# A change to a kernel

A Trainium2 kernel in raw Bass. Each change is traced through the code before it is run; then its result is given, and at the end why.

## The inputs

From the reference program:

~~~python
kernel_name = 'mk_adaln_d1_jaxref_r4_b4c9d0'
~~~

The reference program's inputs, by name, type and shape:

~~~text
L0_attn_x: float32 [1, 4096, 256]
L0_attn_Wq: float32 [256, 256]
L0_attn_bq: float32 [256]
L0_attn_Wk: float32 [256, 256]
L0_attn_bk: float32 [256]
L0_attn_Wv: float32 [256, 256]
L0_attn_bv: float32 [256]
L0_attn_Wo: float32 [256, 256]
L0_attn_bo: float32 [256]
L0_ffn_gate_w: float32 [256, 8]
L0_ffn_gate_b: float32 [8]
L0_ffn_W1: float32 [8, 256, 1024]
L0_ffn_b1: float32 [8, 1024]
L0_ffn_W2: float32 [8, 1024, 256]
L0_ffn_b2: float32 [8, 256]
L0_c: float32 [1, 256]
L0_wmod: float32 [256, 1536]
~~~

## The kernel

This version passes the check below. Parts that the changes do not touch are left out, as marked.

~~~python
from contextlib import ExitStack
import concourse.bass as bass
from concourse import mybir
ALU = mybir.AluOpType
ACT = mybir.ActivationFunctionType
AX = mybir.AxisListType
F32 = mybir.dt.float32
F32R = mybir.dt.float32r
BF16 = mybir.dt.bfloat16
U32 = mybir.dt.uint32
I32 = mybir.dt.int32
P = 128
S = 4096
D = 256
KD = D // P
H = 16
HD = D // H
GH = 4
G = H // GH
NT = S // P
C = 512
NC = S // C
CB = C // P
TERMS = 6
ROWS = TERMS * HD
STACK = ROWS + 3
PARTS = 3 * HD
E = 8
FF = 1024 // P
TILES = (2 * S + E * (P - 1)) // P
# ... lines 31 to 39 left out
LOADS = 4
K_TERM = [0, 0, 0, 1, 1, 2]
Q_TERM = [0, 1, 2, 0, 1, 0]
# ... lines 43 to 51 left out
def load_stack(eng, to, parts, order, heads, tokens, done, rows=STACK):
    for row, of, n in stack_runs(order, rows):
        eng.dma_start(to[row:row + n], parts[of:of + n, heads, tokens]).then_inc(done, 16)
class Tally:
    def __init__(self, sem, base=0):
        self.sem, self.base, self.n = sem, base, 0
# ... lines 58 to 62 left out
def attention_inputs(nc, dram, keep):
    with ExitStack() as ctx:
        def sb(name, shape, dt):
            return ctx.enter_context(nc.sbuf_tensor(name, shape, dt))
        def psum(name, shape, dt):
            return ctx.enter_context(nc.psum_tensor(name, shape, dt))
        def sem(name):
            return ctx.enter_context(nc.semaphore(name))
        ident, gates, v, mod_cols = keep["ident"], keep["gates"], keep["v"], keep["mod_cols"]
# ... lines 72 to 116 left out
        x_in = [sem(f"x_in_{n}") for n in range(LOADS)]
# ... lines 118 to 130 left out
        turned = sem("turned")
# ... lines 132 to 198 left out
        def _(act):
# ... lines 200 to 213 left out
            nc.scalar.copy(mod_raw[:], ps_turn[:, 0, 0:8]).then_inc(act_step, 1)
            nc.scalar.copy(gate_raw[:], ps_k[:, 0, :].rearrange("p (a d) -> p a d", a=2)).then_inc(act_step, 1)
            act.wait_ge(var_ready, 1)
            nc.scalar.activation(std[:], var[:], ACT.Sqrt, bias=eps[:, 0:1]).then_inc(std_ready, 1)
# ... lines 218 to 220 left out
            def normalise(c):
                u = c % 2
                if c >= 2:
                    act.wait_ge(turned, c - 1)
                for j in range(CB):
                    t = c * CB + j
                    nc.scalar.activation(xn[:, u, j, :], x[:, t, :], ACT.Identity, scale=rstd[:, t:t + 1],
                                         bias=shift[:, t:t + 1]).then_inc(xn_ready, 1)
            def modulate(c):
                u = c % 2
                if c >= 2:
                    act.wait_ge(v_ready, c - 1)
                act.wait_ge(turned, c + 1)
                for k in range(KD):
                    nc.scalar.activation(hT_high[:, u, k, :], ps_turn[:, k, :], ACT.Identity,
                                         scale=mod_cols[:, 2 + k:3 + k],
                                         bias=mod_cols[:, k:k + 1]).then_inc(high_ready, 1)
                for k in range(KD):
                    nc.scalar.activation(hT[:, u, k, :], ps_turn[:, k, :], ACT.Identity,
                                         scale=mod_cols[:, 2 + k:3 + k],
                                         bias=mod_cols[:, k:k + 1]).then_inc(h_ready, 1)
            def keep_one(c, n, full, ps, scale, bias):
# ... lines 243 to 245 left out
                for m in range(KD):
                    nc.scalar.activation(full[:, m, :], ps[:, m, :], ACT.Identity, scale=scale,
                                         bias=bias[:, m:m + 1]).then_inc(kq_kept, 1)
# ... lines 249 to 259 left out
        def _(pe):
# ... lines 261 to 276 left out
            def turn(c):
# ... lines 278 to 285 left out
                last.then_inc(turned, 1)
            def project(c, n_out, w_high, w_low, ps):
# ... lines 288 to 291 left out
                for m in range(KD):
                    cols = slice(m * P, (m + 1) * P)
# ... lines 294 to 318 left out
        def _(dve):
# ... lines 320 to 326 left out
            nc.vector.tensor_tensor(silu[:, 3, :], silu[:, 2, :], ccol[:], ALU.mult).then_inc(silu_ready, 1)
            dve.wait_ge(silu_ready, 1)
            dve.wait_ge(pool_step, 2)
            for k in range(KD):
                nc.vector.tensor_scalar(silu_rows[:, k, :], ones[:], silu[:, 3, k:k + 1], None,
                                        ALU.mult).then_inc(rows_ready, 1)
            for n in range(LOADS):
                dve.wait_ge(x_in[n], 16)
                with dve.Fori(n * NT // LOADS, (n + 1) * NT // LOADS) as t:
                    nc.vector.bn_stats(stats[:, bass.ds(t, 1), :].rearrange("p a s -> p (a s)"),
                                       x[:, bass.ds(t, 1), :].rearrange("p a d -> p (a d)")).then_inc(stats_ready, 1)
# ... lines 338 to 345 left out
            nc.vector.scalar_tensor_tensor(out=var[:], in0=dev2[:], scalar=0.25, in1=m2d[:], op0=ALU.mult,
                                           op1=ALU.add).then_inc(var_ready, 1)
# ... lines 348 to 350 left out
            nc.vector.scalar_tensor_tensor(out=shift[:], in0=mean2[:], scalar=-0.5, in1=rstd[:], op0=ALU.mult,
                                           op1=ALU.mult).then_inc(norm_ready, 1)
# ... lines 353 to 364 left out
            nc.vector.scalar_tensor_tensor(out=gates[:], in0=gate_sign[:], scalar=-1.0, in1=gate_size[:],
                                           op0=ALU.add, op1=ALU.mult).then_inc(cols_ready, 1)
            dve.wait_ge(w_in, 16 * 6)
            def split(c, n, full, parts, kept):
                u = c % 2
                dve.wait_ge(kq_kept, (2 * c + n + 1) * KD)
                if c >= 2:
                    dve.wait_ge(kept[u], 16 * (c // 2))
# ... lines 373 to 378 left out
                nc.vector.tensor_tensor(parts[:, u, 2], full[:], parts[:, u, 1],
                                        ALU.subtract).then_inc(parts_ready, 1)
            def split_low(c):
# ... lines 382 to 385 left out
                nc.vector.tensor_tensor(hT_low[:, 0], hT[:, u], hT_high[:, u], ALU.subtract).then_inc(low_ready, 1)
            rows = bv_rows[:].rearrange("p (h d) -> p h d", h=H)
            split_low(0)
            for c in range(NC):
# ... lines 390 to 394 left out
                nc.vector.tensor_tensor(v[:, c * CB:(c + 1) * CB, :, 0:HD],
                                        ps_v[:].rearrange("p j (h d) -> p j h d", h=H),
                                        rows.unsqueeze(1).to_broadcast([P, CB, H, HD]),
                                        ALU.add).then_inc(v_kept, 1)
# ... lines 399 to 404 left out
def score_shifts(nc, dram, keep):
    with ExitStack() as ctx:
        def sb(name, shape, dt):
            return ctx.enter_context(nc.sbuf_tensor(name, shape, dt))
        def psum(name, shape, dt):
            return ctx.enter_context(nc.psum_tensor(name, shape, dt))
        def sem(name):
            return ctx.enter_context(nc.semaphore(name))
        ident = keep["ident"]
# ... lines 414 to 418 left out
        SETS = H * NT // P
# ... lines 420 to 435 left out
        rest = sb("sh_rest", [P, SETS, P], F32)
# ... lines 437 to 453 left out
        turned = sem("sh_turned")
# ... lines 455 to 457 left out
        def load(eng, n, name):
            for part in range(TOKEN_PARTS):
                for m in range(KD):
                    of = dram[name][0:HD, m * HH:(m + 1) * HH, part * W:(part + 1) * W]
                    eng.dma_start(high[n][:, m, part * W:(part + 1) * W], of.rearrange("d h s -> h d s")
                                  ).then_inc(high_in[n][part], 16)
# ... lines 464 to 496 left out
        def _(pe):
# ... lines 498 to 518 left out
            nc.tensor.transpose(ps_small[0:H, 0:P], longest[:], ident[:]).then_inc(small_ready, 1)
# ... lines 520 to 526 left out
            ins.then_inc(turned, 1)
            pe.wait_ge(shift_ready, 2)
            nc.tensor.transpose(ps_small[0:1, 2 * P:3 * P], widest[:], ident[:]).then_inc(small_ready, 1)
        @block.vector
        def _(dve):
            dve.wait_ge(high_in[0][0], 16 * KD)
            dve.wait_ge(pool_step, 4)
            for m in range(KD):
                nc.vector.tensor_tensor(first_keys[:, m],
                                        high[0][:, m, 0:FIRST_KEYS].unsqueeze(1).to_broadcast([P, HH, FIRST_KEYS]),
                                        own[:].unsqueeze(2).to_broadcast([P, HH, FIRST_KEYS]),
                                        ALU.mult).then_inc(keys_ready, 1)
# ... lines 539 to 551 left out
            nc.vector.scalar_tensor_tensor(out=bound2[:], in0=ps_norm[1][:], scalar=SLACK * SLACK,
                                           in1=longest[:].unsqueeze(2).to_broadcast([P, H, NT]),
                                           op0=ALU.mult, op1=ALU.mult).then_inc(bound2_ready, 1)
# ... lines 555 to 559 left out
            nc.vector.tensor_scalar(shift[:], width[:], -1.0, None, ALU.mult).then_inc(shift_ready, 1)
# ... lines 561 to 565 left out
            dve.wait_ge(turned, 1)
# ... lines 567 to 570 left out
            nc.vector.tensor_copy(parts[:, 1], rest[:]).then_inc(parts_ready, 1)
            dve.wait_ge(parts_ready, 2)
            nc.vector.tensor_tensor(parts[:, 2], rest[:], parts[:, 1], ALU.subtract).then_inc(parts_ready, 1)
# ... lines 574 to 581 left out
def row_maxima(nc, dram, keep):
    with ExitStack() as ctx:
        def sb(name, shape, dt):
            return ctx.enter_context(nc.sbuf_tensor(name, shape, dt))
        def psum(name, shape, dt):
            return ctx.enter_context(nc.psum_tensor(name, shape, dt))
        def sem(name):
            return ctx.enter_context(nc.semaphore(name))
        ident, ident_bf, mask = keep["ident"], keep["ident_bf"], keep["mask_qk"]
# ... lines 591 to 593 left out
        Q_IN = 16 * len(stack_runs(Q_TERM, ROWS))
        CUT = 5
        k_rows = sb("mx_k_rows", [ROWS, GH, S], BF16)
        q_rows = sb("mx_q_rows", [ROWS, GH, C], BF16)
# ... lines 598 to 605 left out
        q_in = sem("mx_q_in")
        scored = sem("mx_scored")
        reduced = sem("mx_reduced")
        joined = sem("mx_joined")
        turned = sem("mx_turned")
# ... lines 611 to 621 left out
        def _(sp):
            sp.sem_inc(stored, 16)
            needed = sp.value_load(keep["too_wide"][0:1, 0:1], min_val=0, max_val=1)
            with sp.If(needed > 0):
                with sp.Fori(0, G) as g:
                    with sp.Fori(0, NC) as tile:
                        r = g * NC + tile
                        sp.wait_ge(turned, r + 1)
# ... lines 630 to 635 left out
                            to = dram["q_parts"][PARTS + part, bass.ds(g * GH, GH), bass.ds(tile * C, C)]
# ... lines 637 to 640 left out
        def _(pe):
            pe.sem_inc(turned, 1)
            needed = pe.value_load(keep["too_wide"][0:1, 0:1], min_val=0, max_val=1)
            with pe.If(needed > 0):
                with pe.Fori(0, G) as g:
                    def tile_scores(tile, last):
                        base = pe.snap(g * GROUP_UNITS + units_before(tile))
                        r = g * NC + tile
                        pe.wait_ge(q_in, r * Q_IN + Q_IN)
                        pe.wait_ge(k_in, r * K_IN + K_IN)
                        unit = 0
                        for h in range(GH):
                            for j in range(CB):
# ... lines 654 to 663 left out
                                ins.then_inc(scored, 1)
                                unit += 1
                        if not last:
                            for h in range(GH):
# ... lines 668 to 671 left out
                                nc.tensor.matmul(out, ident_bf[:], mask[:], start=False, stop=True).then_inc(scored, 1)
                                unit += 1
                        if not isinstance(tile, int) or tile > 0:
                            with pe.Fori(0, tile) as kc:
                                for u in range(U):
                                    pe.wait_ge(reduced, base + kc * U + (unit + u + 1))
                                    h, j = u // CB, u % CB
                                    nc.tensor.matmul(ps[:, (unit + u) % BANKS, :], q_rows[:, h, j * P:(j + 1) * P],
                                                     k_rows[:, h, bass.ds(kc * C, C)], start=True,
                                                     stop=True).then_inc(scored, 1)
                        pe.wait_ge(joined, g * GROUP_JOINS + joins_before(tile) + tile * 2 + (0 if last else 2))
                        pe.wait_ge(cut, r * CUT + 1)
                        nc.tensor.transpose(ps_turn[:, 0:P], best[:], ident[:]).then_inc(turned, 1)
                    over_tiles(pe, tile_scores)
        @block.vector
        def _(dve):
# ... lines 688 to 690 left out
            with dve.If(needed > 0):
                with dve.Fori(0, G) as g:
                    def tile_maxima(tile, last):
# ... lines 694 to 696 left out
                        dve.wait_ge(turned, r + 1)
                        unit = 0
                        for h in range(GH):
                            for j in range(CB):
                                dve.wait_ge(scored, base + (unit + 1))
# ... lines 702 to 705 left out
                        if not last:
                            for h in range(GH):
                                dve.wait_ge(scored, base + (unit + 1))
# ... lines 709 to 714 left out
                        if not isinstance(tile, int) or tile > 0:
                            with dve.Fori(0, tile) as kc:
                                dve.wait_ge(joined, joins + kc * 2 + (0 if last else 2))
                                for u in range(U):
                                    dve.wait_ge(scored, base + kc * U + (unit + u + 1))
# ... lines 720 to 723 left out
                        dve.wait_ge(turned, r + 2)
# ... lines 725 to 737 left out
def attention(nc, dram, keep):
    with ExitStack() as ctx:
        def sb(name, shape, dt):
            return ctx.enter_context(nc.sbuf_tensor(name, shape, dt))
        def psum(name, shape, dt):
            return ctx.enter_context(nc.psum_tensor(name, shape, dt))
        def sem(name):
            return ctx.enter_context(nc.semaphore(name))
        ident, v, mixed = (keep[n] for n in ("ident", "v", "mixed"))
        CT = 32
        BANKS = 3
        WIDE = BANKS * C
        RING = 6
        LAG = 3
        TILE_COUNT = G * NC
# ... lines 753 to 759 stand in the diff
        warm = sb("at_warm", [P, 1], F32)
        zeros = sb("at_zeros", [P, CT], F32)
        ps_s = psum("at_scores", [P, 2, WIDE], F32)
# ... lines 763 to 769 stand in the diff
        q_there = sem("at_q_there")
        pv_done = sem("at_pv_done")
        masked = sem("at_masked")
        out_read = sem("at_out_read")
        turned = sem("at_turned")
        inverted = sem("at_inverted")
        normed = sem("at_normed")
        def tile_steps(tile):
            steps = []
            edges = [j for j in (2, 4, 3) if tile * CB + j < NT]
            column = 0
            for j in edges:
                width = C - (j - 1) * P
                steps.append([tile * CB + j, C - width, 0 if j == 2 else 1, 0 if j == 2 else column, width])
                column += 0 if j == 2 else GH * width
            for n, kb in enumerate([tile * CB + 1] + [b for b in range(tile * CB + 1)]):
                steps.append([kb, 0, 2, n * GH * C, C])
            return steps
# ... lines 788 to 793 left out
        def chunk_base(g, tile):
            return g * group_chunks + sum(chunks_of[:tile])
# ... lines 796 to 807 left out
        def edge_runs(tile, n):
            runs = []
            for i, step in enumerate(tiles[tile]):
# ... lines 811 to 817 left out
                    + sum(masks_of[tile][:n + 1]))
        block = ctx.enter_context(nc.Block())
        @block.sync
        def _(sp):
            def load_keys(g):
                half = g % 2
                load_stack(sp, k_rows[:, half * GH * S:(half + 1) * GH * S].rearrange("r (h s) -> r h s", h=GH),
# ... lines 825 to 846 stand in the diff
                    while done < width:
                        at = column + done
                        part = min(width - done, C - at % C)
                        q = q_at + h * C + first + done
                        k = k_at + h * S + kb * P
                        for b in range(0, P, CT):
                            ins = nc.tensor.matmul(ps_s[b:b + CT, c % 2, at:at + part], k_rows[:, k + b:k + b + CT],
                                                   q_rows[:, q:q + part], start=True, stop=True)
                        done += part
                ins.then_inc(scored, 1)
            def product(g, tile, i):
# ... lines 858 to 862 left out
                if kb > tile * CB:
                    pe.wait_ge(masked, masks_upto(g, tile, place(step, GH - 1)[0]))
# ... lines 865 to 871 left out
            def transposes(r):
# ... lines 873 to 877 left out
                ins.then_inc(turned, 1)
# ... lines 879 to 883 left out
            def products(upto):
                while pv[0] < G:
                    g, tile, i = pv
                    if chunk_base(g, tile) + place(tiles[tile][i], GH - 1)[0] >= upto:
# ... lines 888 to 890 left out
                    if pv[2] == len(tiles[tile]):
                        pv[1:] = [tile + 1, 0]
                        if tile + 1 == NC:
                            pv[0:2] = [g + 1, 0]
            turn = 0
            for c, (g, tile, n) in enumerate(order):
# ... lines 897 to 903 stand in the diff
                    turn += 1
                products(c - LAG + 1)
            for upto in range(len(order) - LAG + 1, len(order) + 1):
                pe.wait_ge(exped, upto + 1)
                products(upto)
            transposes(turn)
        @block.gpsimd
        def _(pool):
            for c, (g, tile, n) in enumerate(order):
                for k, (column, spacing, count) in enumerate(edge_runs(tile, n)):
# ... lines 914 to 925 left out
        def _(act):
            nc.scalar.activation(warm[:], ident[:, 0:1], ACT.Exp).then_inc(exped, 1)
            for c, (g, tile, n) in enumerate(order):
                act.wait_ge(scored, c + 1)
# ... lines 930 to 937 left out
        def _(dve):
# ... lines 939 to 941 left out
            for r in range(TILE_COUNT):
                g, tile = r // NC, r % NC
                dve.wait_ge(pv_done, step_base(g, tile) + len(tiles[tile]))
                if r > 0:
                    dve.wait_ge(turned, r)
                nc.vector.tensor_copy(out_T[:], ps_o[:]).then_inc(out_read, 1)
                dve.wait_ge(turned, r + 1)
# ... lines 949 to 952 left out
                nc.vector.tensor_tensor(to.rearrange("p j (h d) -> p j h d", h=GH), heads[:, :, :, 0:HD],
                                        inv[:].unsqueeze(3).to_broadcast([P, CB, GH, HD]),
                                        ALU.mult).then_inc(normed, 1)
def route(nc, dram, keep):
    with ExitStack() as ctx:
        def sb(name, shape, dt):
            return ctx.enter_context(nc.sbuf_tensor(name, shape, dt))
        def psum(name, shape, dt):
            return ctx.enter_context(nc.psum_tensor(name, shape, dt))
        def sem(name):
            return ctx.enter_context(nc.semaphore(name))
        ident, gates, mod_cols, mixed = (keep[n] for n in ("ident", "gates", "mod_cols", "mixed"))
# ... lines 965 to 988 left out
        both = sb("rt_both", [P, CB, E], BF16)
# ... lines 990 to 1011 left out
        owner = sb("rt_owner", [P, TILES + 1], F32)
# ... lines 1013 to 1019 left out
        x_in = [sem(f"rt_x_in_{u}") for u in range(2)]
# ... lines 1021 to 1035 left out
        x_turned = sem("rt_x_turned")
        h_kept = sem("rt_h_kept")
        scored = sem("rt_scored")
# ... lines 1039 to 1048 left out
        ends_ready = sem("rt_ends_ready")
        ends_cleared = sem("rt_ends_cleared")
        bias_ready = sem("rt_bias_ready")
        x_v = dram["x"].rearrange("a (t p) d -> p (a t) d", p=P)
        block = ctx.enter_context(nc.Block())
        def pairs(eng, body, begin, end):
            with eng.Fori(begin, end) as it:
# ... lines 1056 to 1062 stand in the diff
        def _(sp):
            def store_sum(c):
                chunk = bass.ds(c * CB, CB)
                sp.dma_start(sum_v[:, chunk, :], mixed[:, chunk, :]).then_inc(x_stored, 16)
            def load(c, u, it):
                chunk = bass.ds(c * CB, CB)
                sp.wait_ge(m_turned, c + 1)
                sp.dma_start(m_now[:, u], mixed[:, chunk, :]).then_inc(m_in[u], 16)
                sp.wait_ge(sum_ready, c + 1)
# ... lines 1072 to 1081 stand in the diff
                             dram["W2"][e].rearrange("e (f p) d -> p (e f) d", p=P)
                             ).then_inc(keep["weights_in"], 16)
            def load_more(c, u, it):
                load(c, u, it)
                load_w2(c)
            for u in range(2):
                load_more(u, u, 0)
            pairs(sp, load_more, 1, PAIRS // 2)
            pairs(sp, load, PAIRS // 2, PAIRS)
            sp.dma_start(keep["b2"][:], dram["b2"].rearrange("(a e) d -> a e d", a=1).partition_broadcast(P)
                         ).then_inc(keep["weights_in"], 16)
# ... lines 1093 to 1095 left out
            sp.dma_start(dram["sums"][S:S + P, :], zeros[:, 0:D]).then_inc(x_stored, 16)
            sp.wait_ge(ends_ready, 1)
            for e in range(E):
                end = sp.value_load(end_int[0:1, e:e + 1], min_val=e * QROWS, max_val=e * QROWS + S)
                sp.dma_start(dram["queue"][bass.ds(end, P), :], zeros[:]).then_inc(ends_cleared, 16)
# ... lines 1101 to 1106 left out
        def _(pool):
# ... lines 1108 to 1127 left out
            nc.gpsimd.tensor_tensor(bo_gated[:], bo_gated[:], gates[:, 0, :], ALU.mult).then_inc(pool_step, 1)
            pool.wait_ge(pool_step, 11)
            def add_bias(c, u, it):
                pool.wait_ge(x_in[u], it * 16 + 16)
                nc.gpsimd.tensor_tensor(x_now[:, u], x_now[:, u],
                                        bo_gated[:].unsqueeze(1).to_broadcast([P, CB, D]),
                                        ALU.add).then_inc(x_biased, 1)
# ... lines 1135 to 1153 left out
        def _(pe):
            pe.wait_ge(w_in, 16 * 5)
            nc.tensor.transpose(ps_t[:, 0, 0:E * FF], b1_rows[:], ident[0:E * FF, 0:E * FF]).then_inc(b1_turned, 1)
# ... lines 1157 to 1159 left out
            pe.sem_inc(scored, 1)
            pe.wait_ge(pool_step, 11)
            def project(c, u, it):
                pe.wait_ge(m_in[u], it * 16 + 16)
# ... lines 1164 to 1176 left out
            def score_chunk(c, u):
# ... lines 1178 to 1183 left out
                ins.then_inc(x_turned, 1)
# ... lines 1185 to 1190 left out
                ins.then_inc(scored, 1)
# ... lines 1192 to 1215 left out
        def _(act):
# ... lines 1217 to 1222 left out
            act.dma_start(b1_rows[:], dram["b1"].rearrange("e (f p) -> (e f) p", p=P)).then_inc(w_in, 16)
            act.wait_ge(b1_turned, 1)
            nc.scalar.copy(keep["b1"][:], ps_t[:, 0, 0:E * FF]).then_inc(bias_ready, 1)
# ... lines 1226 to 1232 left out
            def keep_turned(c):
                act.wait_ge(m_turned, c + 3)
                act.wait_ge(projected, c + 1)
                nc.scalar.copy(aT[:], ps_a[:]).then_inc(a_kept, 1)
            def normalise(c, u, it):
                act.wait_ge(var_ready, c + 1)
                nc.scalar.activation(std[:], mean_var[:, :, 1], ACT.Sqrt, bias=eps[:, 0:1]).then_inc(std_ready, 1)
                act.wait_ge(norm_ready, c + 1)
                if not isinstance(it, int) or it > 0:
                    act.wait_ge(scattered[u], it * SCATTERS)
                for j in range(CB):
                    nc.scalar.activation(xs[:, u, j, 0:D], mixed[:, bass.ds(c * CB + j, 1), :].rearrange("p a d -> p (a d)"),
                                         ACT.Identity, scale=rstd[:, j:j + 1],
                                         bias=shift[:, j:j + 1]).then_inc(xs_ready, 1)
                act.wait_ge(x_turned, c + 1)
                act.wait_ge(scored, c + 1)
                for k in range(KD):
                    ins = nc.scalar.activation(hT[:, k, :], ps_t[:, k, :], ACT.Identity,
                                               scale=mod_cols[:, 6 + k:7 + k], bias=mod_cols[:, 4 + k:5 + k])
# ... lines 1252 to 1263 left out
        def _(dve):
# ... lines 1265 to 1272 left out
            def sum_chunk(c, u):
                step = Tally(dve_step, c * STEPS + first)
                dve.wait_ge(projected, c + 2)
                nc.vector.tensor_tensor(gated[:], ps_o[:], gates[:, 0, :].unsqueeze(1).to_broadcast([P, CB, D]),
                                        ALU.mult).then_inc(o_read, 1)
# ... lines 1278 to 1280 left out
                nc.vector.tensor_tensor(chunk, gated[:], x_now[:, u], ALU.add).then_inc(sum_ready, 1)
# ... lines 1282 to 1296 left out
                nc.vector.scalar_tensor_tensor(out=shift[:], in0=mean_var[:, :, 0], scalar=-1.0, in1=rstd[:],
                                               op0=ALU.mult, op1=ALU.mult).then_inc(norm_ready, 1)
                assert step.n == STEPS
            def route_chunk(c, u):
# ... lines 1301 to 1305 left out
                dve.wait_ge(scored, c + 2)
                nc.vector.tensor_tensor(score[:], ps_g[:, 0:CB * E].rearrange("p (j e) -> p j e", e=E),
                                        gate_b[:].unsqueeze(1).to_broadcast([P, CB, E]),
                                        ALU.add).then_inc(score_kept, 1)
# ... lines 1310 to 1385 left out
            step.inc(nc.vector.tensor_scalar(keep["owner"][:], owner[0:1, :], -1.0, None, ALU.add))
            step.inc(nc.vector.tensor_scalar(keep["owner_of"][:], owner[:], -1.0 - E, None, ALU.add))
            step.inc(nc.vector.tensor_tensor(begun[0:1], begun[0:1],
                                             offset_step[:].unsqueeze(1).to_broadcast([1, TILES + 1, E]), ALU.mult))
            step.wait(dve)
            step.inc(nc.vector.tensor_reduce(row[:], begun[0:1], AX.X, ALU.add))
            step.wait(dve)
            step.inc(nc.vector.scalar_tensor_tensor(out=row[:], in0=tile_no[0:1, :], scalar=float(P), in1=row[:],
                                                    op0=ALU.mult, op1=ALU.subtract))
            step.wait(dve)
            step.inc(nc.vector.tensor_scalar(keep["row_of_tile"][:], row[:], queue_end[0:1, E - 1:E], None, ALU.min))
            step.wait(dve)
def experts(nc, dram, keep):
    with ExitStack() as ctx:
        def sb(name, shape, dt):
            return ctx.enter_context(nc.sbuf_tensor(name, shape, dt))
        def psum(name, shape, dt):
# ... lines 1403 to 1410 stand in the diff
        sign = sb("ex_sign", [P, 1], F32)
        padding = sb("ex_padding", [P, 1], F32)
        lead = sb("ex_lead", [P, TILES], F32)
        grown = sb("ex_grown", [P, TILES], F32)
        den = sb("ex_den", [P, 1], F32)
# ... lines 1416 to 1421 stand in the diff
        ps_x = psum("ex_ps_x", [P, C], F32)
        ps_h = [psum(f"ex_ps_h_{i}", [P, C], F32) for i in range(HALVES)]
        ps_hT = psum("ex_ps_hT", [P, FF, P], F32)
# ... lines 1425 to 1430 stand in the diff
        h_copied = [sem(f"ex_h_copied_{i}") for i in range(HALVES)]
        h_turned = sem("ex_h_turned")
        rectified = sem("ex_rectified")
        out_done = sem("ex_out_done")
        y_ready = sem("ex_y_ready")
        y_added = sem("ex_y_added")
        meta_step = sem("ex_meta_step")
        meta_read = sem("ex_meta_read")
        grown_ready = sem("ex_grown_ready")
# ... lines 1440 to 1473 stand in the diff
                pool.indirect_dma_start(dram["sums"],
                                        bass.IndirectOffsetOnAxis(ap=answer_to[:, tile:tile + 1], axis=0),
                                        y[:, tile % 2, :], None, compute_op=ALU.add).then_inc(y_added, 16)
            pool.wait_ge(y_added, 16 * TILES)
        @block.tensor
        def _(pe):
            def turn_rows(tile, u, loads):
                pe.wait_ge(x_in[u], loads * 16)
                pe.wait_ge(xT_ready, tile + 1)
# ... lines 1483 to 1499 stand in the diff
                pe.wait_ge(rectified, tile * FF + FF)
                for f in range(FF):
                    ins = nc.tensor.transpose(ps_hT[:, f, :], h[:, f * P:(f + 1) * P], ident[:])
                ins.then_inc(h_turned, 1)
            def second_layer(tile, u):
                e = pe.value_load(owner[0:1, bass.ds(tile, 1)], min_val=0, max_val=E - 1)
                pe.wait_ge(rectified, tile * FF + 2 * FF)
                pe.wait_ge(y_ready, tile + 1)
                for f in range(FF):
                    ins = nc.tensor.matmul(ps_y[u][:, 0:D], hT[:, f, :],
# ... lines 1510 to 1532 stand in the diff
                nc.scalar.activation(grown[:, bass.ds(tile, 1)], lead[:, bass.ds(tile, 1)],
# ... lines 1534 to 1556 stand in the diff
                row = x_tile[:, u, :]
                step.inc(nc.vector.tensor_scalar(sign[:], row[:, FIRST:FIRST + 1], owner_of[:, bass.ds(tile, 1)], 2.0,
                                                 ALU.is_equal, ALU.mult))
                step.inc(nc.vector.tensor_scalar(padding[:], row[:, TOKEN:TOKEN + 1], 0.0, spill[:, 0:1],
                                                 ALU.is_equal, ALU.mult))
                step.wait(dve)
                step.inc(nc.vector.scalar_tensor_tensor(out=lead[:, bass.ds(tile, 1)], in0=sign[:], scalar=-1.0,
                                                        in1=row[:, APART:APART + 1], op0=ALU.add, op1=ALU.mult))
                nc.vector.scalar_tensor_tensor(out=answer_to[:, bass.ds(tile, 1)], in0=padding[:], scalar=-1.0,
                                               in1=row[:, TOKEN:TOKEN + 1], op0=ALU.add,
                                               op1=ALU.add).then_inc(meta_read, 1)
                dve.wait_ge(meta_read, tile + 1)
                assert step.n == META
            def copy_hidden(tile):
                dve.wait_ge(hidden[1], tile + 1)
                nc.vector.tensor_copy(h[:, C:2 * C], ps_h[1][:]).then_inc(h_copied[1], 1)
            SHARE = 3
            def answer(tile, u):
                e = dve.value_load(owner[0:1, bass.ds(tile, 1)], min_val=0, max_val=E - 1)
                step = Tally(share_step, tile * SHARE)
                dve.wait_ge(grown_ready, tile + 1)
                step.inc(nc.vector.tensor_scalar_add(den[:], grown[:, bass.ds(tile, 1)], 1.0))
# ... lines 1579 to 1585 stand in the diff
                step.wait(dve)
# ... lines 1587 to 1610 stand in the diff
        dram[name] = nc.dram_tensor(name, (PARTS + STACK - ROWS, H, S), BF16).ap()
    dram["queue"] = nc.dram_tensor("queue", (E * QROWS, WIDTH), F32).ap()
    dram["sums"] = nc.dram_tensor("sums", (S + P, D), F32).ap()
    with ExitStack() as outer:
        def kept(ctx, name, shape, dt):
            keep[name] = ctx.enter_context(nc.sbuf_tensor("kept_" + name, shape, dt))
        keep = {"weights_in": outer.enter_context(nc.semaphore("weights_in"))}
        kept(outer, "ident", [P, P], F32)
        kept(outer, "gates", [P, 2, D], F32)
        kept(outer, "mod_cols", [P, 8], F32)
        kept(outer, "mixed", [P, NT, D], F32)
        with ExitStack() as inner:
            kept(inner, "ident_bf", [P, P], BF16)
            kept(inner, "mask_qk", [P, P], BF16)
            keep["k_in"] = inner.enter_context(nc.semaphore("k_in"))
            kept(inner, "too_wide", [1, 1], I32)
            kept(inner, "v", [P, NT, H, HD + 1], F32)
            attention_inputs(nc, dram, keep)
            kept(inner, "k_rows", [STACK, 2 * GH * S], BF16)
# ... lines 1630 to 1636 stand in the diff
        kept(outer, "owner_of", [P, TILES + 1], F32)
        kept(outer, "spill", [P, 1], F32)
        kept(outer, "owner", [1, TILES + 1], I32)
        kept(outer, "row_of_tile", [1, TILES + 1], I32)
        route(nc, dram, keep)
        experts(nc, dram, keep)
INPUTS = {
    "x": "L0_attn_x", "Wq": "L0_attn_Wq", "bq": "L0_attn_bq", "Wk": "L0_attn_Wk", "bk": "L0_attn_bk",
    "Wv": "L0_attn_Wv", "bv": "L0_attn_bv", "Wo": "L0_attn_Wo", "bo": "L0_attn_bo",
    "gate_w": "L0_ffn_gate_w", "gate_b": "L0_ffn_gate_b", "W1": "L0_ffn_W1", "b1": "L0_ffn_b1",
    "W2": "L0_ffn_W2", "b2": "L0_ffn_b2", "c": "L0_c", "wmod": "L0_wmod",
# ... lines 1648 to 1653 left out
    arrays, dram = {}, {}
# ... lines 1655 to 1657 left out
        dram[name] = nc.dram_tensor(f"in_{name}", a.shape, mybir.dt.from_np(a.dtype), kind="ExternalInput").ap()
# ... lines 1659 to 1661 left out
~~~

## The check

Each version is built for the chip and then run in the instruction-level simulator with its race detector on. The run must end, and the outputs must be finite and agree with the reference within bounds. A version can fail by a data race, a semaphore race, a deadlock, NaN or inf, wrong values, a read of memory that it has not written, or a refusal by the build. The simulator fills memory that was never written with NaN and refuses most reads of bytes that still belong to an earlier tile. The race detector takes semaphore waits and drains, with what follows from them, as order. Queue order serves between TensorE's matmuls and transposes, except in the row-tile case below; on another engine it does not order a compute instruction's write after an earlier compute instruction's read, whatever the distance. It also counts as data races, when nothing orders them, two engines on one PSUM bank and 32-partition quadrant, reads included; two matmuls from different row tiles of one tiling mode into one bank and quadrant; and two Pool instructions in which different Q7 cores both read or both write the same 16 partitions, the cores being counted from each operand's start partition. A wait on an engine's compute instruction covers its earlier compute instructions. Most reads of SBUF or PSUM bytes last written under another tensor's name are refused, padding included.

## Change 1, to the kernel above

~~~diff
--- before.py
+++ after.py
@@ -753,7 +753,8 @@
         K_IN = 16 * len(stack_runs(K_TERM))
         Q_IN = 16 * len(stack_runs(Q_TERM))
         k_rows = keep["k_rows"]
-        q_rows = sb("at_q_rows", [STACK, 2 * GH * C], BF16)
+        Q_BUFFERS = 3
+        q_rows = sb("at_q_rows", [STACK, Q_BUFFERS * GH * C], BF16)
         probs = sb("at_probs", [P, RING, WIDE], F32)
         out_T = sb("at_out_T", [P, C], F32)
         inv = sb("at_inv", [P, CB, GH], F32)
@@ -763,7 +764,7 @@
         ps_o = psum("at_out", [P, C], F32)
         ps_t = psum("at_turn", [P, CB, P], F32)
         k_in = keep["k_in"]
-        q_in = sem("at_q_in")
+        q_in = [sem(f"at_q_in_{u}") for u in range(Q_BUFFERS)]
         ready = sem("at_ready")
         scored = sem("at_scored")
         exped = sem("at_exped")
@@ -825,22 +826,25 @@
                            dram["k_parts"], K_TERM, slice(g * GH, (g + 1) * GH), slice(0, S), k_in)
             for r in range(TILE_COUNT):
                 g, tile = r // NC, r % NC
-                half = r % 2
-                if r >= 2:
-                    sp.wait_ge(turned, r - 1)
-                load_stack(sp, q_rows[:, half * GH * C:(half + 1) * GH * C].rearrange("r (h s) -> r h s", h=GH),
-                           dram["q_parts"], Q_TERM, slice(g * GH, (g + 1) * GH), slice(tile * C, (tile + 1) * C), q_in)
-                sp.wait_ge(q_in, (r + 1) * Q_IN)
+                u = r % Q_BUFFERS
+                if r >= Q_BUFFERS:
+                    done = r - Q_BUFFERS + 1
+                    sp.wait_ge(scored, chunk_base(done // NC, done % NC))
+                load_stack(sp, q_rows[:, u * GH * C:(u + 1) * GH * C].rearrange("r (h s) -> r h s", h=GH),
+                           dram["q_parts"], Q_TERM, slice(g * GH, (g + 1) * GH), slice(tile * C, (tile + 1) * C),
+                           q_in[u])
                 if tile == 3 and g + 1 < G:
                     sp.wait_ge(k_in, (g + 1) * K_IN)
                     load_keys(g + 1)
             sp.wait_ge(k_in, G * K_IN)
+            for u in range(Q_BUFFERS):
+                sp.wait_ge(q_in[u], Q_IN * len(range(u, TILE_COUNT, Q_BUFFERS)))
         @block.tensor
         def _(pe):
             def scores(g, tile, n, c):
                 if c >= 2:
                     pe.wait_ge(exped, c - 1 + 1)
-                k_at, q_at = (g % 2) * GH * S, ((g * NC + tile) % 2) * GH * C
+                k_at, q_at = (g % 2) * GH * S, ((g * NC + tile) % Q_BUFFERS) * GH * C
                 for i, h, column in pieces(tile, n):
                     kb, first, _, _, width = tiles[tile][i]
                     done = 0
@@ -897,7 +901,8 @@
                 if n == 0:
                     if tile == 0:
                         pe.wait_ge(k_in, (g + 1) * K_IN)
-                    pe.wait_ge(q_in, (g * NC + tile + 1) * Q_IN)
+                    r = g * NC + tile
+                    pe.wait_ge(q_in[r % Q_BUFFERS], (r // Q_BUFFERS + 1) * Q_IN)
                 scores(g, tile, n, c)
                 if n == LAG + 1 and c > LAG + 1:
                     transposes(turn)
@@ -1056,7 +1061,6 @@
                 for u in range(2):
                     body(it * 2 + u, u, it)
         PAIRS = NC // 2
-        W1_SHARE = E // NC
         SCATTERS = CB * 2 * 16
         sum_v = dram["sums"][0:S].rearrange("(t p) d -> p t d", p=P)
         @block.sync
@@ -1072,10 +1076,6 @@
                 sp.dma_start(x_now[:, u], x_v[:, chunk, :]).then_inc(x_in[u], 16)
                 if not isinstance(it, int) or it > 0:
                     store_sum(c - 2)
-                share = bass.ds(c * W1_SHARE, W1_SHARE)
-                sp.dma_start(keep["w1"][:, share].rearrange("p e k f -> p (e k) f"),
-                             dram["W1"][share].rearrange("e (k p) f -> p (e k) f", p=P)
-                             ).then_inc(keep["weights_in"], 16)
             def load_w2(e):
                 e = bass.ds(e, 1)
                 sp.dma_start(keep["w2"][:, e].rearrange("p e f d -> p (e f) d"),
@@ -1403,8 +1403,8 @@
             return ctx.enter_context(nc.psum_tensor(name, shape, dt))
         def sem(name):
             return ctx.enter_context(nc.semaphore(name))
-        ident, mod_cols, w1, w2, b1, b2, owner = (
-            keep[n] for n in ("ident", "mod_cols", "w1", "w2", "b1", "b2", "owner"))
+        ident, mod_cols, w2, b1, b2, owner = (
+            keep[n] for n in ("ident", "mod_cols", "w2", "b1", "b2", "owner"))
         HALVES = FF * P // C
         gates, owner_of, spill = keep["gates"], keep["owner_of"], keep["spill"]
         x_tile = sb("ex_x_tile", [P, 2, WIDTH], F32)
@@ -1416,6 +1416,11 @@
         share = sb("ex_share", [P, 1], F32)
         answer_to = sb("ex_answer_to", [P, TILES], U32)
         xT = sb("ex_xT", [P, KD, P], F32)
+        xT_high = sb("ex_xT_high", [P, KD, P], F32R)
+        xT_low = sb("ex_xT_low", [P, KD, P], F32R)
+        w1 = sb("ex_w1", [P, 2, KD, FF * P], F32)
+        w1_high = sb("ex_w1_high", [P, 2, KD, FF * P], F32R)
+        w1_low = sb("ex_w1_low", [P, 2, KD, FF * P], F32R)
         h = sb("ex_h", [P, FF * P], F32)
         hT = sb("ex_hT", [P, FF, P], F32)
         y = sb("ex_y", [P, 2, D], F32)
@@ -1425,6 +1430,11 @@
         ps_y = [psum(f"ex_ps_y_{u}", [P, C], F32) for u in range(2)]
         x_in = [sem(f"ex_x_in_{u}") for u in range(2)]
         w2_in = sem("ex_w2_in")
+        w1_in = [sem(f"ex_w1_in_{u}") for u in range(2)]
+        w1_rounded = sem("ex_w1_rounded")
+        w1_rest = [sem(f"ex_w1_rest_{k}") for k in range(KD)]
+        xT_full = sem("ex_xT_full")
+        xT_rounded = sem("ex_xT_rounded")
         x_turned = sem("ex_x_turned")
         xT_ready = sem("ex_xT_ready")
         hidden = [sem(f"ex_hidden_{i}") for i in range(HALVES)]
@@ -1440,34 +1450,48 @@
         share_step = sem("ex_share_step")
         out_stored = sem("ex_out_stored")
         block = ctx.enter_context(nc.Block())
-        def over_queue(eng, body, done=0):
-            with eng.Fori(done, (TILES - 1) // 2) as it:
-                for u in range(2):
-                    body(it * 2 + (u + 1), (u + 1) % 2, it)
         @block.sync
         def _(sp):
             sp.sem_inc(x_turned, 2)
             def load(tile, u):
                 sp.wait_ge(x_turned, tile + 1)
-                if not isinstance(tile, int) or tile >= 2:
+                if tile >= 2:
                     sp.wait_ge(meta_read, tile - 1)
                 row = sp.value_load(keep["row_of_tile"][0:1, bass.ds(tile, 1)], min_val=0, max_val=E * QROWS - P)
                 sp.dma_start(x_tile[:, u, :], dram["queue"][bass.ds(row, P), :]).then_inc(x_in[u], 16)
+            def load_w1(tile, u):
+                if tile >= 2:
+                    for k in range(KD):
+                        sp.wait_ge(w1_rest[k], tile - 1)
+                e = sp.value_load(owner[0:1, bass.ds(tile, 1)], min_val=0, max_val=E - 1)
+                sp.dma_start(w1[:, u], dram["W1"][bass.ds(e, 1)].rearrange("e (k p) f -> p (e k) f", p=P)
+                             ).then_inc(w1_in[u], 16)
+            load_w1(0, 0)
             load(0, 0)
             load(1, 1)
+            load_w1(1, 1)
             for e in range(E - 3, E):
                 sp.dma_start(w2[:, e], dram["W2"][e].rearrange("(f p) d -> p f d", p=P)).then_inc(w2_in, 16)
-            load(2, 0)
-            over_queue(sp, lambda tile, u, it: load(tile, u), done=1)
-            load(TILES, TILES % 2)
-            sp.wait_ge(x_in[TILES % 2], 16 * ((TILES + 1) // 2))
+            for tile in range(2, TILES):
+                load(tile, tile % 2)
+                load_w1(tile, tile % 2)
             sp.wait_ge(y_added, 16 * TILES)
             sp.dma_start(dram["out"].rearrange("a (p t) d -> p (a t d)", p=P),
                          dram["sums"][0:S].rearrange("(p t) d -> p (t d)", p=P)).then_inc(out_stored, 16)
             sp.wait_ge(out_stored, 16)
         @block.gpsimd
         def _(pool):
+            def rest(tile):
+                pool.wait_ge(w1_rounded, tile + 1)
+                if tile >= 2:
+                    pool.wait_ge(hidden[HALVES - 1], tile - 1)
+                nc.gpsimd.tensor_tensor(w1_low[:, tile % 2, 1], w1[:, tile % 2, 1], w1_high[:, tile % 2, 1],
+                                        ALU.subtract).then_inc(w1_rest[1], 1)
+            rest(0)
+            rest(1)
             for tile in range(TILES):
+                if tile + 2 < TILES:
+                    rest(tile + 2)
                 pool.wait_ge(y_ready, tile + 3)
                 if tile > 0:
                     pool.wait_ge(y_added, 16 * tile)
@@ -1483,17 +1507,18 @@
                 for k in range(KD):
                     ins = nc.tensor.transpose(ps_x[:, k * P:(k + 1) * P], x_tile[:, u, k * P:(k + 1) * P], ident[:])
                 ins.then_inc(x_turned, 1)
-            def first_layer(tile):
-                e = pe.value_load(owner[0:1, bass.ds(tile, 1)], min_val=0, max_val=E - 1)
+            def first_layer(tile, u):
                 pe.wait_ge(xT_ready, tile + 2)
+                for k in range(KD):
+                    pe.wait_ge(w1_rest[k], tile + 1)
                 for i in range(HALVES):
                     pe.wait_ge(h_copied[i], tile + 1)
-                    for k in range(KD):
-                        ins = nc.tensor.matmul(ps_h[i][:], xT[:, k, :],
-                                               w1[:, bass.ds(e, 1), k, i * C:(i + 1) * C].rearrange(
-                                                   "p a f -> p (a f)"), start=k == 0, stop=k == KD - 1)
+                    cols = slice(i * C, (i + 1) * C)
+                    for n, (x_part, w) in enumerate(((xT_high, w1_high), (xT_high, w1_low), (xT_low, w1_high))):
+                        for k in range(KD):
+                            ins = nc.tensor.matmul(ps_h[i][:], x_part[:, k, :], w[:, u, k, cols],
+                                                   start=n == 0 and k == 0, stop=n == 2 and k == KD - 1)
                     ins.then_inc(hidden[i], 1)
-                return e
             def turn_hidden(tile):
                 for i in range(HALVES):
                     pe.wait_ge(h_copied[i], tile + 2)
@@ -1510,23 +1535,40 @@
                                            w2[:, bass.ds(e, 1), f, :].rearrange("p a d -> p (a d)"),
                                            start=f == 0, stop=f == FF - 1)
                 ins.then_inc(out_done, 1)
-            pe.wait_ge(keep["weights_in"], 16 * (1 + NC + E - 3))
+            pe.wait_ge(keep["weights_in"], 16 * (1 + E - 3))
             turn_rows(0, 0, 1)
-            first_layer(0)
+            first_layer(0, 0)
             pe.wait_ge(w2_in, 16 * 3)
             turn_rows(1, 1, 1)
             turn_hidden(0)
             def tile_steps(tile, u, it):
-                first_layer(tile)
-                turn_rows(tile + 1, 1 - u, it + 2)
+                first_layer(tile, u)
+                if tile + 1 < TILES:
+                    turn_rows(tile + 1, 1 - u, it + 2)
                 second_layer(tile - 1, 1 - u)
                 turn_hidden(tile)
-            over_queue(pe, tile_steps)
+            for tile in range(1, TILES):
+                tile_steps(tile, tile % 2, (tile - 1) // 2)
             second_layer(TILES - 1, (TILES - 1) % 2)
         @block.scalar
         def _(act):
             act.sem_inc(h_copied[0], 1)
             act.sem_inc(rectified, FF)
+            def round_w1(tile):
+                u = tile % 2
+                act.wait_ge(w1_in[u], (tile // 2 + 1) * 16)
+                if tile >= 2:
+                    act.wait_ge(hidden[HALVES - 1], tile - 1)
+                    for k in range(KD):
+                        act.wait_ge(w1_rest[k], tile - 1)
+                nc.scalar.copy(w1_high[:, u], w1[:, u]).then_inc(w1_rounded, 1)
+            def modulate(tile):
+                act.wait_ge(x_turned, tile + 3)
+                act.wait_ge(xT_ready, tile + 1)
+                for k in range(KD):
+                    ins = nc.scalar.activation(xT[:, k, :], ps_x[:, k * P:(k + 1) * P], ACT.Identity,
+                                               scale=mod_cols[:, 6 + k:7 + k], bias=mod_cols[:, 4 + k:5 + k])
+                ins.then_inc(xT_full, 1)
             def tile_steps(tile):
                 e = act.value_load(owner[0:1, bass.ds(tile, 1)], min_val=0, max_val=E - 1)
                 act.wait_ge(meta_read, tile + 1)
@@ -1534,23 +1576,37 @@
                                      ACT.Exp).then_inc(grown_ready, 1)
                 act.wait_ge(hidden[0], tile + 1)
                 nc.scalar.copy(h[:, 0:C], ps_h[0][:]).then_inc(h_copied[0], 1)
+                if tile + 1 < TILES:
+                    modulate(tile + 1)
+                if tile + 2 < TILES:
+                    round_w1(tile + 2)
                 act.wait_ge(h_turned, tile + 1)
                 for f in range(FF):
                     nc.scalar.activation(hT[:, f, :], ps_hT[:, f, :], ACT.Relu,
                                          bias=b1[:, bass.ds(e * FF + f, 1)]).then_inc(rectified, 1)
-            tile_steps(0)
-            over_queue(act, lambda tile, u, it: tile_steps(tile))
+            round_w1(0)
+            modulate(0)
+            round_w1(1)
+            for tile in range(TILES):
+                tile_steps(tile)
         @block.vector
         def _(dve):
             dve.sem_inc(h_copied[1], 1)
             dve.sem_inc(xT_ready, 1)
             dve.sem_inc(y_ready, 2)
-            def modulate(tile):
-                dve.wait_ge(x_turned, tile + 3)
-                for k in range(KD):
-                    ins = nc.vector.tensor_scalar(xT[:, k, :], ps_x[:, k * P:(k + 1) * P], mod_cols[:, 6 + k:7 + k],
-                                                  mod_cols[:, 4 + k:5 + k], ALU.mult, ALU.add)
-                ins.then_inc(xT_ready, 1)
+            def split_x(tile):
+                dve.wait_ge(xT_full, tile + 1)
+                if tile >= 1:
+                    dve.wait_ge(hidden[HALVES - 1], tile)
+                nc.vector.tensor_copy(xT_high[:], xT[:]).then_inc(xT_rounded, 1)
+                dve.wait_ge(xT_rounded, tile + 1)
+                nc.vector.tensor_tensor(xT_low[:], xT[:], xT_high[:], ALU.subtract).then_inc(xT_ready, 1)
+            def rest(tile):
+                dve.wait_ge(w1_rounded, tile + 1)
+                if tile >= 2:
+                    dve.wait_ge(hidden[HALVES - 1], tile - 1)
+                nc.vector.tensor_tensor(w1_low[:, tile % 2, 0], w1[:, tile % 2, 0], w1_high[:, tile % 2, 0],
+                                        ALU.subtract).then_inc(w1_rest[0], 1)
             META = 3
             def read_meta(tile, u):
                 step = Tally(meta_step, tile * META)
@@ -1579,7 +1635,7 @@
                 step.wait(dve)
                 step.inc(nc.vector.reciprocal(share[:], den[:]))
                 dve.wait_ge(out_done, tile + 1)
-                if not isinstance(tile, int) or tile >= 2:
+                if tile >= 2:
                     dve.wait_ge(y_added, tile * 16 - 16)
                 step.inc(nc.vector.tensor_tensor(y[:, u, :], ps_y[u][:, 0:D],
                                                  b2[:, bass.ds(e, 1), :].rearrange("p a d -> p (a d)"), ALU.add))
@@ -1587,24 +1643,24 @@
                 nc.vector.scalar_tensor_tensor(out=y[:, u, :], in0=y[:, u, :], scalar=share[:, 0:1],
                                                in1=gates[:, 1, :], op0=ALU.mult, op1=ALU.mult).then_inc(y_ready, 1)
                 assert step.n == SHARE
-            modulate(0)
+            split_x(0)
+            rest(0)
             read_meta(0, 0)
             copy_hidden(0)
-            modulate(1)
+            split_x(1)
             read_meta(1, 1)
-            def tile_steps(tile, u, it):
+            rest(1)
+            rest(2)
+            def tile_steps(tile, u):
                 copy_hidden(tile)
-                modulate(tile + 1)
-                if not isinstance(tile, int) or tile + 1 < TILES:
+                if tile + 1 < TILES:
+                    split_x(tile + 1)
                     read_meta(tile + 1, 1 - u)
+                if tile + 2 < TILES:
+                    rest(tile + 2)
                 answer(tile - 1, 1 - u)
-            for tile in (1, 2):
-                tile_steps(tile, tile % 2, 0)
-            with dve.Fori(1, (TILES - 1) // 2 - 1) as it:
-                for u in range(2):
-                    tile_steps(it * 2 + (u + 1), (u + 1) % 2, it)
-            for tile in (TILES - 2, TILES - 1):
-                tile_steps(tile, tile % 2, 0)
+            for tile in range(1, TILES):
+                tile_steps(tile, tile % 2)
             answer(TILES - 1, (TILES - 1) % 2)
 def adaln_attention_experts(nc, dram):
     for name in ("k_parts", "q_parts"):
@@ -1630,7 +1686,6 @@
             score_shifts(nc, dram, keep)
             row_maxima(nc, dram, keep)
             attention(nc, dram, keep)
-        kept(outer, "w1", [P, E, KD, FF * P], F32)
         kept(outer, "w2", [P, E, FF, D], F32)
         kept(outer, "b1", [P, E * FF], F32)
         kept(outer, "b2", [P, E, D], F32)
~~~

### Trace

1. Hunks in order.
   - Attention: `q_rows` goes from 2 to 3 slots, and `q_in` becomes three semaphores.
   - SP's slot-reuse wait moves from `turned` to `scored`, SP's per-load `q_in` wait goes, and final `q_in` waits are added. PE indexes slots and semaphores by `% Q_BUFFERS`.
   - Route: the W1 load and `W1_SHARE` go.
   - Experts: kept `w1` becomes a two-slot `w1`, with `w1_high`, `w1_low`, `xT_high`, `xT_low` and seven new semaphores. Loops unroll, and the dummy tile TILES goes.
   - SP gains `load_w1`. Pool and DVE gain `rest`. ACT gains `round_w1` and `modulate`. DVE gains `split_x`. PE runs three F32R products.
   - The `weights_in` target drops, and `kept "w1"` goes.

2. q slots: can a load overwrite queries still being read? For r=3, `done`=1 and SP waits `scored` at `chunk_base(0,1)`, all chunks of tile 0. Slot 0 held tile 0. For r=17, done=15 and chunks through tile 14 are covered; 17%3=14%3=2. For r=31, done=29, so tile 28 is finished; both use slot 1. The increment sits on the last matmul of a chunk, and the Trainium skill's TensorE page says matmuls complete in program order. Closed.

3. q semaphores: PE waits `(r // Q_BUFFERS + 1) * Q_IN`: r=0 gives 1·Q_IN, r=3 gives 2·Q_IN on the same semaphore. Load r=3 is issued only after tile 0 scored, hence after PE saw the first Q_IN. No increment of a later load can fill an earlier count. The final waits are 11, 11 and 10 loads, 32 in all.

4. Keys: does `load_keys(g+1)` still follow the last read of its half? At r=8g+3 the wait covers chunks through tile 8g, so group g-1 is fully scored. `k_in` is waited to `(g+1)*K_IN` before more is added. No wait cycle appears: the load of r needs only scores of r-3.

5. Space: queries grow by 4·512·2 = 4 KiB. Visible attention tensors are k_rows 64, q_rows 12, probs 36, v 34, mixed 32 and a few KiB, about 183 of 208 KiB. Experts lose 64 KiB of `w1` and gain 48 + 4 (w1 is 2·2·1024·4 = 16 KiB, three times; xT parts 2·1 KiB need only 2).

6. Correction to step 5: the xT parts add 1 KiB each, 2 KiB, so experts gain 50 KiB against 64 lost. PSUM is unchanged.

7. `weights_in`: old 16·(1+8+5), new 16·(1+5). Eight W1 loads went. Visible W2 loads are c=0..3 plus b2; the fifth is in lines 1093-1095, not printed, and the old constant implies it. Consistent.

8. TILES = 9208//128 = 71. W1 slots: `load_w1(tile)` for tile≥2 waits both `w1_rest[k]` ≥ tile-1. For tile 2 that means rest(0) on DVE and Pool, each behind `w1_rounded` ≥ 1, so ACT's read is covered too. `w1_in[0]` is 16, then 32; ACT waits (tile//2+1)·16, and tile 70 waits 576 = 36 loads. The second load cannot precede ACT's first wait. All DMA bytes are written before the copy reads them.

9. `w1_high`: round_w1(2) waits `hidden[1]` ≥ 1 (first_layer(0) finished reading) and both `w1_rest` ≥ 1 (subtracts finished reading). `w1_low`: rest(2) waits `hidden[1]` ≥ 1, and that PE increment follows `w1_rest` ≥ 1, which also orders each engine's own earlier write. Indices 0 (DVE) and 1 (Pool) fill both halves before PE waits both at tile+1. All Pool operands start at partition 0, so Q7 cores keep their own partitions.

10. `xT`: modulate(1) on ACT waits `x_turned` ≥ 4 and `xT_ready` ≥ 2, the latter after split_x(0)'s subtract, so DVE is done with `xT`. split_x(1) waits `hidden[1]` ≥ 1, so PE is done with both parts; through PE's `xT_ready` wait this also orders DVE's own earlier read of `xT_high`. Inside, `xT_rounded` closes the read after write. Could turn_rows(1) write `ps_x` while ACT reads? It waits `xT_ready` ≥ 2, which follows `xT_full` ≥ 1. Closed.

11. `read_meta` has no `x_in` wait of its own: the printed lines run from `step = Tally` straight to `row = x_tile`. It formerly leaned on DVE's `x_turned` wait. Now split_x(tile) before it waits `xT_full`, ACT waited `x_turned` ≥ tile+3, and PE waited `x_in`. The chain holds.

12. Deadlock, first trips.
   - SP loads tiles 0 and 1. PE turns 0 (`x_turned`=3). ACT rounds 0, modulates 0, rounds 1. DVE splits 0 (`xT_ready`=2) and rests 0; Pool rests 0 and 1.
   - first_layer(0) gives hidden=1; turn_rows(1) gives `x_turned`=4. ACT tile 0 copies, modulates 1, then round_w1(2) needs `w1_in[0]`=32. SP load(2) needs `x_turned` ≥ 3 and `meta_read` ≥ 1, both met; load_w1(2) needs rests at 1, met.
   - turn_hidden(0) proceeds independently, and DVE reaches rest(2) with `w1_rounded`=3.

13. Middle trip t: first_layer(t) needs Pool rest(t), in Pool's iteration t-2, after `y_ready` ≥ t, i.e. answer(t-3) in DVE's steps(t-2). That answer needs `out_done` from PE steps(t-2). All precede PE steps(t). ACT round_w1(t+2) in its steps(t) needs rest(t) and hidden[1] ≥ t+1, neither waiting on that rounding. DVE rest(t+2) precedes answer(t-1) and needs only that rounding and hidden. No cycle.

14. Last trip t=70: PE skips turn_rows, ACT skips modulate and rounding, DVE skips split, meta and rest, and SP stops at 70. `turn_rows(70, 0, it+2)` at tile 69: it=34, loads=36, matching slot 0's 36 loads. The dropped tile-71 `x_in` wait matches its dropped load.

15. Operands: DVE already subtracts an F32R high part from F32 and ACT fills `hT_high`; the new forms copy these. Pool reads and writes SBUF only, as the PSUM page of the Trainium skill demands. Each `ps_h` half is one 512-column bank, with a single start (n=0,k=0) over six matmuls. Three terms drop only low·low, a tiny error, and routing is not fed by it. Unrolled `value_load` calls, 141 on SP (71 rows, 71 owners: 142), may press on registers; no printed line decides this.

16. Forecast: no fault was found. The riskiest new access is round_w1's overwrite of `w1_high` with three readers; `act.wait_ge(hidden[HALVES - 1], tile - 1)` and the `w1_rest` waits close it. The remaining doubt is register use in the unrolled loops. The version should pass.

Verdict before the run: it passes the check (chance of passing: 77 in 100).

### Result

The version passed the check. It also gave the right result on a Trainium2 chip.

## Why change 1 passed

A near version failed with a data race:

~~~text
PsumBankConflict: PSUM bank conflict (core 0): Activation READ(ex_ps_x) and the earlier DVE READ(ex_ps_x) both use PSUM bank 0, partitions 0-31, and nothing orders them: the earlier instruction is DVE instruction #586 and engine Activation is only synchronized with DVE instructions through #584.
[cut]
~~~

From that version to this one (the hunks that bear on the fault; 4 others are left out):

~~~diff
--- before.py
+++ after.py
@@ -1564,12 +1563,11 @@
                         act.wait_ge(w1_rest[k], tile - 1)
                 nc.scalar.copy(w1_high[:, u], w1[:, u]).then_inc(w1_rounded, 1)
-            def round_x(tile):
+            def modulate(tile):
                 act.wait_ge(x_turned, tile + 3)
-                if tile >= 1:
-                    act.wait_ge(hidden[HALVES - 1], tile)
+                act.wait_ge(xT_ready, tile + 1)
                 for k in range(KD):
-                    ins = nc.scalar.activation(xT_high[:, k, :], ps_x[:, k * P:(k + 1) * P], ACT.Identity,
+                    ins = nc.scalar.activation(xT[:, k, :], ps_x[:, k * P:(k + 1) * P], ACT.Identity,
                                                scale=mod_cols[:, 6 + k:7 + k], bias=mod_cols[:, 4 + k:5 + k])
-                ins.then_inc(xT_rounded, 1)
+                ins.then_inc(xT_full, 1)
             def tile_steps(tile):
                 e = act.value_load(owner[0:1, bass.ds(tile, 1)], min_val=0, max_val=E - 1)
@@ -1597,11 +1595,9 @@
             dve.sem_inc(xT_ready, 1)
             dve.sem_inc(y_ready, 2)
-            def modulate(tile):
-                dve.wait_ge(x_turned, tile + 3)
-                for k in range(KD):
-                    ins = nc.vector.tensor_scalar(xT[:, k, :], ps_x[:, k * P:(k + 1) * P], mod_cols[:, 6 + k:7 + k],
-                                                  mod_cols[:, 4 + k:5 + k], ALU.mult, ALU.add)
-                ins.then_inc(xT_full, 1)
+            def split_x(tile):
                 dve.wait_ge(xT_full, tile + 1)
+                if tile >= 1:
+                    dve.wait_ge(hidden[HALVES - 1], tile)
+                nc.vector.tensor_copy(xT_high[:], xT[:]).then_inc(xT_rounded, 1)
                 dve.wait_ge(xT_rounded, tile + 1)
                 nc.vector.tensor_tensor(xT_low[:], xT[:], xT_high[:], ALU.subtract).then_inc(xT_ready, 1)
~~~

The easiest place to break was `ps_x`, filled by PE's transposes in `turn_rows`. Its only reader is now ACT's `modulate`. DVE's `split_x` starts behind `dve.wait_ge(xT_full, tile + 1)` and takes its data from `xT` in SBUF, so ACT and DVE never meet on that bank. PE's next transposes into it wait `pe.wait_ge(xT_ready, tile + 1)`. That count is reached only after the `split_x` of the tile before, hence after ACT's `xT_full`.

The near version had two readers. ACT's `round_x` read `ps_x` into `xT_high` and DVE's `modulate` read it into `xT`. Both waited `x_turned`, which PE increments; neither waited for the other. The message names exactly this pair: "Activation READ(ex_ps_x) and the earlier DVE READ(ex_ps_x)" on bank 0, partitions 0-31. Which tile it was is not printed.

The deciding rule is in the check: two engines on one PSUM bank and quadrant need an order, reads included. The Trainium skill's PSUM page agrees: a ScalarE read against a VectorE read raised `PSUM_COLLISION` in every measured run. Before the change, DVE's `modulate` was the printed reader of `ps_x`, and it was alone.

Reuse of the `w1` slots is held by the `w1_rest` waits, reuse of `w1_high` by `w1_rest` and `hidden`, reuse of `w1_low` by `hidden`, and reuse of the query slots by `scored`.

The trace in hindsight. The forecast was right. Step 10 decided it: it followed `ps_x` from `x_turned` through `xT_full` and `xT_ready`, closing PE's rewrite against ACT's read. It did not say that DVE's read of `ps_x` had gone, which is what the near version's message turns on.

Step 5's "48 + 4" should be 48 + 2, as step 6 puts right. Step 15's "141 on SP" should be 142, 71 rows plus 71 owners, as its own parenthesis shows.

Step 15 also leaned on the dtypes of `hT_high` and `hT_low`, which stand in left-out lines. Step 7 took the fifth W2 load from the old constant.

The pass settles the doubt over registers in the unrolled loops and accepts the F32R operands.

To carry over. When work on a PSUM tile is split between ScalarE and VectorE, check that the two reads of a bank are ordered with each other, since a shared wait on TensorE's write does not do it. Having one engine read the bank and the other take an SBUF copy behind a semaphore closes it.
